# Rework of how the softmax shift rows reach the transposed queries in the causal attention: a vector-engine block transpose and SBUF-to-SBUF DMAs replace the second PE transpose, with a four-slot `qT` and a new sync-engine schedule

A Trainium2 kernel in raw Bass, reviewed for correctness before it was run.

## The reference

~~~python
import numpy as np
import jax
import jax.numpy as jnp
def _softmax(x, axis=-1):
    return jax.nn.softmax(x, axis=axis)
def _gelu(x):
    return jax.nn.gelu(x, approximate=True)
def _silu(x):
    return jax.nn.silu(x)
def _sigmoid(x):
    return jax.nn.sigmoid(x)
def _layernorm(x, axis=-1, eps=1e-05):
    m = jnp.mean(x, axis=axis, keepdims=True)
    v = jnp.var(x, axis=axis, keepdims=True)
    return (x - m) / jnp.sqrt(v + eps)
def _scatter_add(tgt, idx, src, axis=0):
    return tgt.at[idx].add(src)
def _segment_sum(src, seg, n):
    return jax.ops.segment_sum(src, seg, n)
kernel_name = 'mk_seq_postln_d1_jaxref_r8_4de9b0'
def setup_inputs(seed: int=0):
    np.random.seed(seed)
    _w = jnp.asarray
    def _L0_attn_setup():
        import jax, jax.numpy as jnp
        import numpy as np
        B, N, DIM = (4, 128, 128)
        HEADS, DH = (16, 64)
        INNER = HEADS * DH
        PROJ_H = max(16, DH // 8)
        TOP_K = 32
        TEMP = 1.0
        SCALE = DH ** (-0.5)
        LN_EPS = 1e-05
        def _soma_gate(token_feat, ln_g, ln_b, w1, b1, w2, b2):
            mu = token_feat.mean(axis=-1, keepdims=True)
            var = token_feat.var(axis=-1, keepdims=True)
            H = (token_feat - mu) * jax.lax.rsqrt(var + LN_EPS) * ln_g + ln_b
            h = jax.nn.gelu(H @ w1.T + b1, approximate=False)
            scores = (h @ w2.T + b2)[..., 0]
            scores = scores / (TEMP + 1e-12)
            topk_vals, topk_idx = jax.lax.top_k(scores, TOP_K)
            b_idx = jnp.arange(scores.shape[0])[:, None]
            scores = jnp.full_like(scores, -1000000000.0).at[b_idx, topk_idx].set(topk_vals)
            return jax.nn.sigmoid(scores)
        key = jax.random.key(seed)
        ks = jax.random.split(key, 9)
        s = 0.02
        return {'x': jax.random.normal(ks[0], (B, N, DIM), dtype=jnp.float32), 'w_qkv': jax.random.normal(ks[1], (3 * INNER, DIM), dtype=jnp.float32) * s, 'w_out': jax.random.normal(ks[2], (DIM, INNER), dtype=jnp.float32) * s, 'b_out': jnp.zeros((DIM,), dtype=jnp.float32), 'ln_g': jnp.ones((DH,), dtype=jnp.float32), 'ln_b': jnp.zeros((DH,), dtype=jnp.float32), 'w1': jax.random.normal(ks[3], (PROJ_H, DH), dtype=jnp.float32) * s, 'b1': jnp.zeros((PROJ_H,), dtype=jnp.float32), 'w2': jax.random.normal(ks[4], (1, PROJ_H), dtype=jnp.float32) * s, 'b2': jnp.zeros((1,), dtype=jnp.float32)}
    _L0_attn_in = _L0_attn_setup()
    def _L0_ffn_setup():
        import jax, jax.numpy as jnp
        import numpy as np
        EMB = 128
        HEADS = 16
        SEQ = 256
        LATENT = 64
        N_EXP = 8
        TOP_K = 2
        EXP_DIM = 256
        BATCH = 2
        EPS = 1e-06
        def _rmsnorm(x, g):
            return x * jax.lax.rsqrt(jnp.mean(x * x, axis=-1, keepdims=True) + EPS) * g
        def _mla(h, Wq, Wdkv, Wuk, Wuv, Wo):
            B, S, D = h.shape
            hd = D // HEADS
            q = (h @ Wq).reshape(B, S, HEADS, hd)
            c = h @ Wdkv
            k = (c @ Wuk).reshape(B, S, HEADS, hd)
            v = (c @ Wuv).reshape(B, S, HEADS, hd)
            scores = jnp.einsum('bqhd,bkhd->bhqk', q, k) / jnp.sqrt(jnp.asarray(hd, h.dtype))
            causal = jnp.tril(jnp.ones((S, S), bool))
            scores = jnp.where(causal, scores, jnp.asarray(-1000000000.0, h.dtype))
            a = jax.nn.softmax(scores, axis=-1)
            out = jnp.einsum('bhqk,bkhd->bqhd', a, v).reshape(B, S, D)
            return out @ Wo
        def _moe(h, gate_w, w1, w2):
            B, S, D = h.shape
            t = h.reshape(B * S, D)
            logits = t @ gate_w
            top_v, top_i = jax.lax.top_k(logits, TOP_K)
            gates = jax.nn.softmax(top_v, axis=-1)
            T = t.shape[0]
            combine = jnp.zeros((T, N_EXP), t.dtype).at[jnp.arange(T)[:, None], top_i].add(gates)
            hid = jax.nn.silu(jnp.einsum('td,edh->teh', t, w1))
            ye = jnp.einsum('teh,ehd->ted', hid, w2)
            out = jnp.einsum('te,ted->td', combine, ye)
            return out.reshape(B, S, D)
        key = jax.random.key(seed)
        ks = jax.random.split(key, 12)
        s = 0.02
        return {'x': jax.random.normal(ks[0], (BATCH, SEQ, EMB), jnp.float32), 'g1': jnp.ones((EMB,), jnp.float32), 'Wq': jax.random.normal(ks[1], (EMB, EMB), jnp.float32) * s, 'Wdkv': jax.random.normal(ks[2], (EMB, LATENT), jnp.float32) * s, 'Wuk': jax.random.normal(ks[3], (LATENT, EMB), jnp.float32) * s, 'Wuv': jax.random.normal(ks[4], (LATENT, EMB), jnp.float32) * s, 'Wo': jax.random.normal(ks[5], (EMB, EMB), jnp.float32) * s, 'g2': jnp.ones((EMB,), jnp.float32), 'gate_w': jax.random.normal(ks[6], (EMB, N_EXP), jnp.float32) * s, 'w1': jax.random.normal(ks[7], (N_EXP, EMB, EXP_DIM), jnp.float32) * s, 'w2': jax.random.normal(ks[8], (N_EXP, EXP_DIM, EMB), jnp.float32) * s}
    _L0_ffn_in = _L0_ffn_setup()
    _d = {'L0_attn_x': _L0_attn_in['x'], 'L0_attn_w_qkv': _L0_attn_in['w_qkv'], 'L0_attn_w_out': _L0_attn_in['w_out'], 'L0_attn_b_out': _L0_attn_in['b_out'], 'L0_attn_ln_g': _L0_attn_in['ln_g'], 'L0_attn_ln_b': _L0_attn_in['ln_b'], 'L0_attn_w1': _L0_attn_in['w1'], 'L0_attn_b1': _L0_attn_in['b1'], 'L0_attn_w2': _L0_attn_in['w2'], 'L0_attn_b2': _L0_attn_in['b2'], 'L0_ffn_g1': _L0_ffn_in['g1'], 'L0_ffn_Wq': _L0_ffn_in['Wq'], 'L0_ffn_Wdkv': _L0_ffn_in['Wdkv'], 'L0_ffn_Wuk': _L0_ffn_in['Wuk'], 'L0_ffn_Wuv': _L0_ffn_in['Wuv'], 'L0_ffn_Wo': _L0_ffn_in['Wo'], 'L0_ffn_g2': _L0_ffn_in['g2'], 'L0_ffn_gate_w': _L0_ffn_in['gate_w'], 'L0_ffn_w1': _L0_ffn_in['w1'], 'L0_ffn_w2': _L0_ffn_in['w2']}
    _x0 = _d['L0_attn_x']
    _d['L0_attn_x'] = jax.random.normal(jax.random.fold_in(jax.random.key(seed), 1), (8, 512, 128), dtype=_x0.dtype)
    del _x0
    return _d
def reference(L0_attn_x, L0_attn_w_qkv, L0_attn_w_out, L0_attn_b_out, L0_attn_ln_g, L0_attn_ln_b, L0_attn_w1, L0_attn_b1, L0_attn_w2, L0_attn_b2, L0_ffn_g1, L0_ffn_Wq, L0_ffn_Wdkv, L0_ffn_Wuk, L0_ffn_Wuv, L0_ffn_Wo, L0_ffn_g2, L0_ffn_gate_w, L0_ffn_w1, L0_ffn_w2):
    def _L0_attn_ref(x, w_qkv, w_out, b_out, ln_g, ln_b, w1, b1, w2, b2):
        import jax, jax.numpy as jnp
        import numpy as np
        B, N, DIM = (4, 128, 128)
        HEADS, DH = (16, 64)
        INNER = HEADS * DH
        PROJ_H = max(16, DH // 8)
        TOP_K = 32
        TEMP = 1.0
        SCALE = DH ** (-0.5)
        LN_EPS = 1e-05
        def _soma_gate(token_feat, ln_g, ln_b, w1, b1, w2, b2):
            mu = token_feat.mean(axis=-1, keepdims=True)
            var = token_feat.var(axis=-1, keepdims=True)
            H = (token_feat - mu) * jax.lax.rsqrt(var + LN_EPS) * ln_g + ln_b
            h = jax.nn.gelu(H @ w1.T + b1, approximate=False)
            scores = (h @ w2.T + b2)[..., 0]
            scores = scores / (TEMP + 1e-12)
            topk_vals, topk_idx = jax.lax.top_k(scores, TOP_K)
            b_idx = jnp.arange(scores.shape[0])[:, None]
            scores = jnp.full_like(scores, -1000000000.0).at[b_idx, topk_idx].set(topk_vals)
            return jax.nn.sigmoid(scores)
        Bx, Nx, _ = x.shape
        qkv = x @ w_qkv.T
        q, k, v = jnp.split(qkv, 3, axis=-1)
        to_heads = lambda t: t.reshape(Bx, Nx, HEADS, DH).transpose(0, 2, 1, 3)
        q, k, v = (to_heads(q), to_heads(k), to_heads(v))
        dots = jnp.einsum('bhid,bhjd->bhij', q, k) * SCALE
        q_mean = q.mean(axis=1)
        gate = _soma_gate(q_mean, ln_g, ln_b, w1, b1, w2, b2)
        dots = dots * (gate[:, None, :, None] * gate[:, None, None, :])
        attn = jax.nn.softmax(dots, axis=-1)
        out = jnp.einsum('bhij,bhjd->bhid', attn, v)
        out = out.transpose(0, 2, 1, 3).reshape(Bx, Nx, INNER)
        return out @ w_out.T + b_out
    def _L0_ffn_ref(x, g1, Wq, Wdkv, Wuk, Wuv, Wo, g2, gate_w, w1, w2):
        import jax, jax.numpy as jnp
        import numpy as np
        EMB = 128
        HEADS = 16
        SEQ = 256
        LATENT = 64
        N_EXP = 8
        TOP_K = 2
        EXP_DIM = 256
        BATCH = 2
        EPS = 1e-06
        def _rmsnorm(x, g):
            return x * jax.lax.rsqrt(jnp.mean(x * x, axis=-1, keepdims=True) + EPS) * g
        def _mla(h, Wq, Wdkv, Wuk, Wuv, Wo):
            B, S, D = h.shape
            hd = D // HEADS
            q = (h @ Wq).reshape(B, S, HEADS, hd)
            c = h @ Wdkv
            k = (c @ Wuk).reshape(B, S, HEADS, hd)
            v = (c @ Wuv).reshape(B, S, HEADS, hd)
            scores = jnp.einsum('bqhd,bkhd->bhqk', q, k) / jnp.sqrt(jnp.asarray(hd, h.dtype))
            causal = jnp.tril(jnp.ones((S, S), bool))
            scores = jnp.where(causal, scores, jnp.asarray(-1000000000.0, h.dtype))
            a = jax.nn.softmax(scores, axis=-1)
            out = jnp.einsum('bhqk,bkhd->bqhd', a, v).reshape(B, S, D)
            return out @ Wo
        def _moe(h, gate_w, w1, w2):
            B, S, D = h.shape
            t = h.reshape(B * S, D)
            logits = t @ gate_w
            top_v, top_i = jax.lax.top_k(logits, TOP_K)
            gates = jax.nn.softmax(top_v, axis=-1)
            T = t.shape[0]
            combine = jnp.zeros((T, N_EXP), t.dtype).at[jnp.arange(T)[:, None], top_i].add(gates)
            hid = jax.nn.silu(jnp.einsum('td,edh->teh', t, w1))
            ye = jnp.einsum('teh,ehd->ted', hid, w2)
            out = jnp.einsum('te,ted->td', combine, ye)
            return out.reshape(B, S, D)
        x = x + _mla(_rmsnorm(x, g1), Wq, Wdkv, Wuk, Wuv, Wo)
        x = x + _moe(_rmsnorm(x, g2), gate_w, w1, w2)
        return x
    x = L0_attn_x
    x = _layernorm(x + _L0_attn_ref(x, L0_attn_w_qkv, L0_attn_w_out, L0_attn_b_out, L0_attn_ln_g, L0_attn_ln_b, L0_attn_w1, L0_attn_b1, L0_attn_w2, L0_attn_b2), axis=-1)
    x = _layernorm(x + _L0_ffn_ref(x, L0_ffn_g1, L0_ffn_Wq, L0_ffn_Wdkv, L0_ffn_Wuk, L0_ffn_Wuv, L0_ffn_Wo, L0_ffn_g2, L0_ffn_gate_w, L0_ffn_w1, L0_ffn_w2), axis=-1)
    return x
_drawn_inputs = setup_inputs
def setup_inputs(seed=0):
    import zlib
    import numpy as np
    out = dict(_drawn_inputs(seed))
    spreads = {'L0_attn_b_out': (0.0, 0.1),
     'L0_attn_ln_g': (1.0, 0.6),
     'L0_attn_ln_b': (0.0, 0.8),
     'L0_attn_b1': (0.0, 0.8),
     'L0_ffn_g1': (1.0, 0.6),
     'L0_ffn_g2': (1.0, 0.6)}
    factors = {'L0_attn_w_qkv': 8.0,
     'L0_attn_w_out': 8.0,
     'L0_attn_w1': 8.0,
     'L0_attn_w2': 8.0,
     'L0_ffn_Wq': 8.0,
     'L0_ffn_Wdkv': 8.0,
     'L0_ffn_Wuk': 8.0,
     'L0_ffn_Wuv': 8.0,
     'L0_ffn_Wo': 8.0,
     'L0_ffn_gate_w': 4.802,
     'L0_ffn_w1': 4.219,
     'L0_ffn_w2': 4.203}
    for name, (base, spread) in spreads.items():
        noise = np.random.default_rng([zlib.crc32(name.encode()), seed]).standard_normal(out[name].shape)
        drawn = base * np.exp(spread * noise) if base else spread * noise
        out[name] = jnp.asarray(drawn.astype(out[name].dtype))
    for name, factor in factors.items():
        out[name] = (out[name] * factor).astype(out[name].dtype)
    return out
~~~

## The kernel before

This version passed the check below.

Parts that the change does not touch are left out, as marked.

~~~python
from contextlib import ExitStack
import numpy as np
import concourse.bass as bass
from concourse import mybir
ALU = mybir.AluOpType
ACT = mybir.ActivationFunctionType
AX = mybir.AxisListType.X
F32 = mybir.dt.float32
F32R = mybir.dt.float32r
BF16 = mybir.dt.bfloat16
NEG_MAX = float(np.finfo(np.float32).min)
ds = bass.ds
B, T, D = 8, 512, 128
P = 128
C = T // P
NC = B * C
H, DH = 16, 64
INNER = H * DH
NI = INNER // P
HALF = T // 2
TOPK = 32
HB = P // TOPK
NH = B // HB
GH = 16
LN_EPS = 1e-5
RMS_EPS = 1e-6
MH, MD = 16, 8
LAT = 64
NG = MH // 4
R = 32
SHIFT = 3 * MD
NE, EH = 8, 256
BIG = -1e30
ROUNDS_FROM = 6
WARM, IN_GATE, IN_SELECT, IN_SPREAD, IN_SOFTMAX, ROWS_EARLY = 7, 10, 5, 2, 5, 2
WEIGHTED = [slice(0, 10), slice(10, 16)]
class Chain:
    def __init__(self, eng, sem):
        self.eng, self.sem, self.n, self.base = eng, sem, 0, 0
    def __call__(self, ins):
        self.n += 1
        ins.then_inc(self.sem, 1)
        self.eng.wait_ge(self.sem, self.base + self.n)
def head_at(k):
    return 2 * (k % (H // 2)) + k // (H // 2)
def gated_attention(nc, keep, x, xT, wqkvT, woutT, b_out, ln_g, ln_b, w1gT, b1g, w2gT, b2g):
    X, ident, SR, delta = keep["X"], keep["ident"], keep["SR"], keep["delta"]
    ctx = ExitStack()
    with ctx:
        def sb(name, shape, dt=F32):
            return ctx.enter_context(nc.sbuf_tensor(name, shape, dt))
        def sem(name):
            return ctx.enter_context(nc.semaphore(name))
        XT, WQKV, Xg, Xc = (keep[n] for n in ("XT", "WQKV", "Xg", "Xc"))
        WOUT = keep["WOUT"]
# ... lines 56 to 86 left out
        GR = sb("GR", [P, NC, 2 * TOPK + 1])
# ... lines 88 to 91 left out
        BDT = room[:, 4:8, :].rearrange("p k (q t) -> p (k q) t", t=P)
# ... lines 93 to 95 left out
        bank = [ctx.enter_context(nc.psum_tensor(f"a{i}", [P, 512], F32)) for i in range(8)]
# ... lines 97 to 341 left out
        def _(act):
            A = nc.scalar.activation
# ... lines 344 to 421 left out
        def _(dve):
            V_ = nc.vector
# ... lines 424 to 486 left out
            for g in range(2):
                dve.wait_ge(qk_ps, 2 * g + 1)
                V_.tensor_scalar(QK0[:, 4 * g:4 * g + 4, :], bank[g][:, :].rearrange("p (k t) -> p k t", k=4),
                                 DH ** -0.5, None, ALU.mult).then_inc(q_sb, 1)
            m, e_, total, r, u = (mx[:, k, :] for k in range(5))
            for odd in range(2):
                heads = slice(NI * odd, NI * odd + NI)
                src = bank[2 * odd][:, 0:NI * TOPK].rearrange("p (k t) -> p k t", t=TOPK)
                dve.wait_ge(s_ps, odd + 1)
                own(V_.tensor_reduce(m[:, heads], src, AX, ALU.max))
                V_.tensor_scalar(m[:, heads], m[:, heads], 0.0, None, ALU.max).then_inc(m_ready, 1)
                dve.wait_ge(m_ready, odd + 1)
                V_.tensor_tensor(S0[:, heads, :], src, m[:, heads].unsqueeze(2).broadcast_to([P, NI, TOPK]),
                                 ALU.subtract).then_inc(s_shift, 1)
            dve.wait_ge(bdT_zero, 1)
            for odd in range(2):
# ... lines 503 to 527 left out
SCORES = [(cs, p) for cs in ((0, 1), (2,), (3,)) for p in (0, 1)]
WEIGHTS = [(kcs, p) for kcs in ((0,), (1,), (2, 3)) for p in (1, 0)]
SCORE_STEPS, WEIGHT_STEPS = len(SCORES), len(WEIGHTS)
SLOTS = NG * WEIGHT_STEPS
AHEAD = 10
IN_SLOT = {"weight": 0.05, "score": 0.25, "maximum": 0.25, "unit": 0.95}
GATE_AT, SUM_AT, ADD_AT = 1.2, 0.91, 2.22
UNITS = {"usual": (13, 1.0, 3), 6: (13, 1.0, 3), 7: (14.5, 1.0, 4)}
SELECT_AT = (1.7, 5.0, 5.7, 6.21)
VALUE_AT = (4.0, 6.7, 7.5, 7.5)
OF_GROUP = {"keys": -12.05, "queries": -13.2, "shift": -4.1, "again": -3.35, "values": -5.6}
OF_BATCH = {
    ("next", 0): -38.2, ("nextT", 0): -31.5, ("qkv", 0): -29.6, ("parts", 0): -29.59, ("qkv", 1): -29.6,
    ("parts", 1): -29.59, ("qkv", 2): -27.3, ("parts", 2): -27.29, ("qkv", 3): -26.6, ("parts", 3): -26.59,
    ("turn", 0): 8.6, ("turn", 1): 14.6, ("turn", 2): 23.95, ("turn", 3): 26.95, ("attnT", 0): 29.65,
    ("project", 0): 30.8, ("statistics", 0): 30.96, ("moments", 0): 31.4, ("root", 0): 31.61, ("scale", 0): 32.6,
    ("residuals", 0): 38.76, ("tokensT", 0): 35.7, ("split", 0): 36.86, ("logits", 0): 36.9, ("rank", 0): 36.46,
    ("compare", 0): 37.75, ("combine", 0): 40.31, ("norm", 0): 64.85, ("norm root", 0): 65.76,
    ("result", 0): 67.1,
}
OF_SECOND = {
# ... lines 549 to 551 left out
OF_LAST = {
# ... lines 553 to 558 left out
NORMAL = {"apply": 0.0, "deviations": 1.0, "variances": 1.8, "first root": 1.81, "offset": 3.0, "normalize": 3.01}
EARLY = {0: -41.35, 1: -21.75}
NORMALIZE_EARLY = {0: 9.5, 1: -1.0}
NORMAL_FROM = {2: 2.7, 3: 13.7, 4: 22.7, 5: 52.7, 6: 57.7, 7: 94.7}
OTHER_HALF = {
# ... lines 564 to 567 left out
}
UNREAD_AT = [
    -40.11, -40.1, -37.69, -36.7, -34.98, -34.9, -33.39, -32.2, -30.99, -30.0, -24.7, -23.98, -20.98, -16.2, -13.06,
    -9.2, -7.19, -7.06, -5.2, -1.2, -1.19, -0.7, -0.2, -0.19, 0.02, 0.02, 1.02, 3.02, 4.02, 4.3, 5.52, 6.02, 7.02,
    7.02, 9.02, 9.02, 11.94, 12.02, 13.02, 14.02, 15.02, 15.02, 16.02, 18.02, 19.02, 22.02, 23.52, 24.94, 25.02,
    27.02, 28.02, 31.02, 31.52, 31.52, 32.02, 36.02, 37.02, 37.52, 39.02, 44.94, 56.02, 67.8, 91.94, 162.8, 164.02
]
OFFSET_EARLY = -8.9
ROWS_FROM, ROWS_PITCH = -11.5, 1.5
IN_TURN = ("rest", "apply", "half parts", "half scores", "half outputs", "half delta", "turn", "attnT", "project", "tokensT", "logits", "again", "keys", "queries", "nextT", "qkv", "hidden",
           "down")
BANKS = 3
def expert_units(lead):
    units = []
    for e in range(NE):
        upto = 2 * NE if e == NE - 2 else min(2 * NE, 2 * e + lead)
        units += [("hidden", k) for k in range(sum(u[0] == "hidden" for u in units), upto)] + [("down", e)]
    return units
def steps_in_order():
    steps = []
    def put(place, what, b, n):
        steps.append((place, what, b, n))
    for b in range(B):
# ... lines 591 to 618 left out
        if b >= ROWS_EARLY:
            put(ROWS_FROM + ROWS_PITCH * (b - ROWS_EARLY), "rows", b, 0)
        for what, at in NORMAL.items():
            if what == "normalize" and b in EARLY:
                put(NORMALIZE_EARLY[b], what, b, 0)
            elif what == "offset" and b == 1:
                put(OFFSET_EARLY, what, b, 0)
            else:
                put((EARLY[b] if b in EARLY else NORMAL_FROM[b]) + at, what, b, 0)
    for (what, n), at in OTHER_HALF.items():
        put(at, what, 0, n)
    for i, at in enumerate(UNREAD_AT):
        put(at, "unread", 0, i)
    return [step for place, *step in sorted(steps, key=lambda step: step[0])]
def causal_attention_and_experts(nc, keep, out):
    X, ident, identb, maskb = keep["X"], keep["ident"], keep["identb"], keep["maskb"]
    qs, ks, mhalf, SR, delta = (keep[n] for n in ("qs", "ks", "mhalf", "SR", "delta"))
    wqkv, wo, va, late = (keep[n] for n in ("wqkv", "wo", "va", "late"))
    WOUT, QK1, V1, S1, BDT1, OT1 = (keep[n] for n in ("WOUT", "QK1", "V1", "S1", "BDT1", "OT1"))
    w1h, w1l, wexp2, wgate = (keep[n] for n in ("w1h", "w1l", "wexp2", "wgate"))
    ctx = ExitStack()
    with ctx:
        def sb(name, shape, dt=F32):
            return ctx.enter_context(nc.sbuf_tensor(name, shape, dt))
        def sem(name):
            return ctx.enter_context(nc.semaphore(name))
        st1, mv1 = sb("st1", [P, 2, C, 6]), sb("mv1", [P, 2, C, 2])
        ve1, rs1 = sb("ve1", [P, 2, 2, C]), sb("rs1", [P, 4, 2, C])
        both, spare = sb("both", [P, C]), sb("spare2", [P, C])
        spare3 = sb("spare3", [P, 1])
        rv1, off1 = sb("rv1", [P, 2, C]), sb("off1", [P, 4, C])
        xr = sb("xr", [P, C, D])
        xrT = sb("xrT", [P, T])
        qT = sb("qT", [P, 2, T], F32R)
        qT2 = sb("qT2", [P, 2, T], F32R)
        kT = sb("kT", [P, NG, T], F32R)
        top = sb("top", [P, 2, C, 4])
        prob, WQKV, Xg, Xc = (keep[n] for n in ("prob", "WQKV", "Xg", "Xc"))
        oT = keep["oT"]
        rden = sb("rden", [P, NG, C, 4])
        attn = sb("attn", [P, C, D])
        attnT = sb("attnT", [P, T])
        hid = late[:, 0:4, :].rearrange("p (a k) t -> p a k t", a=2)
        tanh = late[:, 4:6, :]
# ... lines 663 to 678 left out
        psS = ctx.enter_context(nc.psum_tensor("psS", [P, 2, 512], F32))
        psW = ctx.enter_context(nc.psum_tensor("psW", [P, 2, 512], F32))
        psV = ctx.enter_context(nc.psum_tensor("psV", [P, 512], F32))
        turns = [ctx.enter_context(nc.psum_tensor(f"turn{k}", [P, 512], F32)) for k in range(BANKS)]
# ... lines 683 to 693 left out
        def is_full(*step):
            return full[bank_of[step][0]]
        def is_free(*step):
            return free[bank_of[step][0]]
        def wait_full(eng, *step):
            eng.wait_ge(is_full(*step), bank_of[step][1] + 1)
        def wait_free(eng, *step):
            eng.wait_ge(is_free(*step), bank_of[step][1] + 1)
        def scores_in(b, n):
            return psW if b == 0 and n < AHEAD and n % 2 else psS
        def scores_used(b, n):
            return n - 1 if b == 0 and n < AHEAD else NG * SCORE_STEPS * b + n
        def wait(eng, name, count):
            if count > 0:
                eng.wait_ge(s[name], count)
        out_v = out.rearrange("b (c p) d -> p (b c) d", p=P)
        block = ctx.enter_context(nc.Block())
        @block.sync
        def _(sp):
            rows = slice(HB, 2 * HB)
            sp.wait_ge(keep["base_out"][1], 16)
            sp.dma_start(keep["base_all"][:, rows, :], keep["rows"][rows, :].unsqueeze(0).broadcast_to([P, HB, D])
                         ).then_inc(keep["base_in"][1], 16)
            for b in range(B):
                sp.wait_ge(s["out_ready"], b + 1)
                if b == B - 1:
                    sp.wait_ge(s["rest_ready"], 1)
                sp.dma_start(out_v[:, C * b:C * b + C, :], outb[:, :, :]).then_inc(s["out_done"], 16)
            sp.wait_ge(s["out_done"], 16 * B)
        @block.gpsimd
        def _(pool):
            own = Chain(pool, s["own_pool"])
            for what, b, n in order:
                if what == "rows":
                    pool.wait_ge(keep["base_in"][b // HB], 16)
                    xb = X[:, C * b:C * b + C, :]
                    pool.tensor_tensor(xb, xb, keep["base_all"][:, b, :].unsqueeze(1).broadcast_to([P, C, D]),
# ... lines 731 to 741 left out
                elif what == "next":
                    pool.wait_ge(s["x_ready"], b + 1 if b > 1 else 1)
                    pool.wait_ge(s["rs1_ready"], b + 1)
                    if b:
                        wait_full(pool, "nextT", b - 1, 0)
                    pool.tensor_tensor(xr[:, :, :], X[:, C * b:C * b + C, :],
                                       rs1[:, b % 4, 1, :].unsqueeze(2).broadcast_to([P, C, D]),
                                       ALU.mult).then_inc(s["xr_ready"], 1)
                elif what == "values":
                    wait_free(pool, "qkv", b, C - 1)
                    wait(pool, "pv_done", C * (NG * (b - 1) + n + 1))
                    pool.tensor_copy(va[:, :, 4 * n:4 * n + 4, 0:MD],
                                     vstage[:, b % 2, :, 4 * MD * n:4 * MD * n + 4 * MD].rearrange(
# ... lines 755 to 759 left out
                elif what == "scale":
                    pool.wait_ge(s["r2_ready"], b + 1)
                    if b:
                        wait_full(pool, "tokensT", b - 1, 0)
                    pool.tensor_tensor(t[:, :, :], x2[:, :, :], r2[:, :].unsqueeze(2).broadcast_to([P, C, D]),
                                       ALU.mult).then_inc(s["t_ready"], 1)
                elif what == "residuals":
                    wait_free(pool, "project", b, 0)
                    wait(pool, "out_ready", b - 1)
                    pool.tensor_tensor(acc[:, b % 2, :, :], X[:, C * b:C * b + C, :], x2[:, :, :],
                                       ALU.add).then_inc(s["both_ready"], 1)
# ... lines 771 to 790 left out
        def _(pe):
            mm, tr = nc.tensor.matmul, nc.tensor.transpose
            for place, step in enumerate(order):
# ... lines 794 to 820 left out
                elif what == "half scores":
                    if n == 0:
                        for i in range(4):
                            wait_free(pe, "half parts", 0, i)
                    rows = slice(DH * n, DH * n + DH)
                    for i in range(NI):
# ... lines 827 to 831 left out
                elif what == "half outputs":
                    pe.wait_ge(s["half_T"], 2)
                    for i in range(4, 6):
                        wait_free(pe, "half parts", 0, i)
                    for k in range(H):
                        h = head_at(k)
# ... lines 838 to 842 left out
                elif what == "half delta":
                    for i in range(2):
                        wait_free(pe, "half outputs", 0, i)
                    for i in range(NI):
                        last = mm(into[:, 0:D], OT1[:, i, :], WOUT[:, i, :], start=(i == 0), stop=(i == NI - 1))
# ... lines 848 to 854 left out
                        last = tr(into[:, P * c:P * c + P], xr[:, c, :], ident[:, :])
                    last.then_inc(is_full(*step), 1)
                elif what == "qkv":
                    if b == 0 and n == 0:
                        pe.wait_ge(s["xrT_first"], 1)
                    elif n == (0 if b else C // 2):
                        wait_free(pe, "nextT", b, 0)
                    mm(into[:, 0:3 * D], xrT[:, P * n:P * n + P], wqkv[:, :], start=True,
                       stop=True).then_inc(is_full(*step), 1)
                elif what in ("keys", "queries", "again"):
                    stack = ks if what == "keys" else qs
                    if what == "again":
                        pe.wait_ge(s["shift_ready"], NG * b + n + 1)
                    elif n == 0:
                        for c in range(C):
                            wait_free(pe, "qkv", b, c)
                    for c in range(C):
                        last = tr(into[:, P * c:P * c + P],
                                  stack[:, b % 2, c, 4 * n:4 * n + 4, :].rearrange("p h r -> p (h r)").bitcast(F32),
                                  ident[:, :])
                    last.then_inc(is_full(*step), 1)
                elif what == "turn":
                    pe.wait_ge(s["oT_sb"], NG * b + n + 1)
                    for c in range(C):
                        last = tr(into[:, P * c:P * c + P], oT[:, n, P * c:P * c + P], ident[:, :])
                    last.then_inc(is_full(*step), 1)
                elif what == "attnT":
                    for g in range(NG):
                        wait_free(pe, "turn", b, g)
                    for c in range(C):
                        last = tr(into[:, P * c:P * c + P], attn[:, c, :], ident[:, :])
                    last.then_inc(is_full(*step), 1)
                elif what == "project":
                    wait_free(pe, "attnT", b, 0)
                    for c in range(C):
                        last = mm(into[:, D * c:D * c + D], attnT[:, P * c:P * c + P], wo[:, :], start=True,
# ... lines 891 to 897 left out
                elif what == "logits":
                    wait_free(pe, "tokensT", b, 0)
                    for c in range(C):
                        last = mm(into[:, NE * c:NE * c + NE], tT[:, P * c:P * c + P], wgate[:, :], start=True,
# ... lines 902 to 910 left out
                elif what == "down":
                    for k in range(2):
                        wait_free(pe, "hidden", b, 2 * n + k)
                    for c in range(C // 2 if (b, n) == (B - 1, NE - 1) else C):
                        for k in range(2):
# ... lines 916 to 924 left out
                elif what == "score":
# ... lines 926 to 928 left out
                    if i == 0:
                        wait_free(pe, "queries", b, g)
                        wait_free(pe, "keys", b, g)
                    wait(pe, "max_ready", scores_used(b, n))
                    for i, c in enumerate(cs):
                        keys = max(P * (c + 1), HALF)
                        for j in range(2):
                            row = R * (2 * p + j)
                            last = mm(scores_in(b, n)[:, j, HALF * i:HALF * i + keys],
                                      qT[row:row + SHIFT, u % 2, P * c:P * c + P], kT[row:row + SHIFT, g, 0:keys],
                                      start=True, stop=True, tile_position=(row, 0))
                    last.then_inc(s["s_ps"], 1)
                elif what == "weight":
                    g, i = divmod(n, WEIGHT_STEPS)
                    u = NG * b + g
                    kcs, p = WEIGHTS[i]
                    if i == 0:
                        wait_free(pe, "again", b, g)
                    if u == 0 and i == 0:
                        wait(pe, "max_ready", AHEAD)
                    wait(pe, "exp_ready", WEIGHT_STEPS * u + i)
                    for i, kc in enumerate(kcs):
                        q0 = min(P * kc, HALF)
                        for j in range(2):
                            row = R * (2 * p + j)
                            last = mm(psW[:, j, HALF * i:HALF * i + T - q0],
                                      kT[row:row + SHIFT + 2, g, P * kc:P * kc + P],
                                      qT2[row:row + SHIFT + 2, u % 2, q0:T], start=True, stop=True,
                                      tile_position=(row, 0))
                    last.then_inc(s["st_ps"], 1)
                elif what == "value":
                    g, kc = divmod(n, C)
                    pe.wait_ge(s["masked"], NG * C * b + n + 1)
                    if kc == 0:
                        pe.wait_ge(s["v_placed"], NG * b + g + 1)
                        wait(pe, "oT_sb", NG * b + g)
                    for a in range(4):
                        last = mm(psV[R * a:R * a + R, P * kc:T], va[:, kc, 4 * g + a, :],
                                  prob[:, kc, a, P * kc:T], start=(kc == 0), stop=(kc == C - 1),
                                  tile_position=(0, R * a))
                    last.then_inc(s["pv_done"], 1)
        @block.scalar
        def _(act):
            A = nc.scalar.activation
            for what, b, n in order:
                u = NG * b + n
                if what in ("nextT", "attnT", "tokensT", "keys", "queries", "again"):
                    wait_full(act, what, b, n)
                    src = bank(what, b, n)
                if what == "normalize":
                    act.wait_ge(s["off1_ready"], b + 1)
                    if b == 0:
                        act.wait_ge(s["xr_first"], C)
                    for c in range(C):
                        last = A(X[:, C * b + c, :], X[:, C * b + c, :], ACT.Identity, bias=off1[:, b % 4, c:c + 1],
                                 scale=rs1[:, b % 4, 0, c:c + 1])
                    last.then_inc(s["x_ready"], 1)
                elif what == "half parts":
                    wait_full(act, what, 0, n)
                    if n < 4:
                        A(QK1[:, 4 * n:4 * n + 4, :], bank(what, 0, n)[:, :].rearrange("p (k t) -> p k t", k=4), ACT.Copy,
                          scale=DH ** -0.5 if n < 2 else 1.0).then_inc(is_free(what, 0, n), 1)
                    else:
                        A(V1[:, 512 * (n - 4):512 * (n - 4) + 512], bank(what, 0, n)[:, :],
                          ACT.Copy).then_inc(is_free(what, 0, n), 1)
                elif what == "half exponentials":
                    for i in range(2):
                        wait_free(act, "half scores", 0, i)
                    A(mh[:, 1, :], mh[:, 0, :], ACT.Exp, scale=-1.0).then_inc(s["half_em"], 1)
                    A(S1, S1, ACT.Exp).then_inc(s["half_exp"], 1)
                elif what == "half outputs":
                    wait_full(act, "half outputs", 0, n)
                    A(OT1[:, 4 * n:4 * n + 4, :], bank("half outputs", 0, n)[:, :].rearrange("p (k t) -> p k t", k=4),
                      ACT.Copy).then_inc(is_free("half outputs", 0, n), 1)
                elif what == "first root" and b == 0:
                    act.wait_ge(s["both_var"], 1)
                    A(both[:, :], ve1[:, 0, 1, :], ACT.Sqrt).then_inc(s["both_root"], 1)
                elif what == "nextT" and b == 0:
                    A(xrT[:, 0:HALF], src[:, 0:HALF], ACT.Copy).then_inc(s["xrT_first"], 1)
                    A(xrT[:, HALF:T], src[:, HALF:T], ACT.Copy).then_inc(is_free(what, b, n), 1)
                elif what == "nextT":
                    A(xrT[:, :], src[:, :], ACT.Copy).then_inc(is_free(what, b, n), 1)
                elif what == "parts":
                    wait_full(act, "qkv", b, n)
                    src = bank("qkv", b, n)
                    q, k = (src[:, D * i:D * i + D].rearrange("p (h m) -> p h m", m=MD).unsqueeze(
# ... lines 1015 to 1021 left out
                    if n == 0:
                        wait(act, "v_placed", NG * (b - 1))
                    if b:
                        A(vstage[:, b % 2, n, :], src[:, 2 * D:3 * D], ACT.Copy).then_inc(s["high_ready"], 1)
                elif what == "attnT":
                    A(attnT[:, :], src[:, :], ACT.Copy).then_inc(is_free(what, b, n), 1)
                elif what == "keys":
                    wait(act, "st_ps", WEIGHT_STEPS * (u - 3))
                    A(kT[:, n, :], src[:, :], ACT.Copy).then_inc(is_free(what, b, n), 1)
                elif what == "queries":
                    wait(act, "s_ps", SCORE_STEPS * (u - 1))
                    A(qT[:, u % 2, :], src[:, :], ACT.Copy).then_inc(is_free(what, b, n), 1)
                elif what == "again":
                    wait(act, "st_ps", WEIGHT_STEPS * (u - 1))
                    A(qT2[:, u % 2, :], src[:, :], ACT.Copy).then_inc(is_free(what, b, n), 1)
                elif what == "tokensT":
                    if b:
                        wait_full(act, "hidden", b - 1, 2 * NE - 1)
                    A(tTh[:, :], src[:, :], ACT.Copy)
                    A(tT[:, :], src[:, :], ACT.Copy).then_inc(is_free(what, b, n), 1)
                elif what == "combine":
                    act.wait_ge(s["lg_shift"], b + 1)
                    A(ex[:, :, :], lgx[:, :, :], ACT.Exp).then_inc(s["lg_exp"], 1)
                elif what == "hidden":
                    if b or n >= 2:
                        before = 2 * NE * b + n - 2
                        wait_free(act, "hidden", before // (2 * NE), before % (2 * NE))
                    wait_full(act, "hidden", b, n)
                    A(tanh[:, n % 2, :], bank("hidden", b, n)[:, :], ACT.Tanh, scale=0.5).then_inc(s["tanh_ready"], 1)
                    if (b, n) == (B - 1, 2 * NE - 1):
                        A(spare3[:, :], keep["eps"][:, :], ACT.Sqrt)
# ... lines 1053 to 1055 left out
                elif what == "moments":
                    wait_free(act, "project", b, 0)
                    wait(act, "r2_ready", b)
                    for c in range(C):
                        last = A(junk[:, c, :], x2[:, c, :], ACT.Square, scale=D ** -0.5, accum_out=ms2[:, c:c + 1])
                    last.then_inc(s["ms2_ready"], 1)
                elif what == "result":
                    act.wait_ge(s["off3_ready"], b + 1)
                    wait(act, "out_done", 16 * b)
                    for c in range(C if b < B - 1 else 1):
                        last = A(outb[:, c, :], acc[:, b % 2, c, :], ACT.Identity, bias=off3[:, c:c + 1],
                                 scale=rs3[:, c:c + 1])
                    last.then_inc(s["out_ready"], 1)
                elif what == "heads":
                    act.wait_ge(s["pv_done"], C * (u + 1))
                    if u == 0:
                        act.wait_ge(s["rows_ready"], B - ROWS_EARLY)
                    if b:
                        wait_full(act, "turn", b - 1, n)
                    A(oT[:, n, :], psV[:, :], ACT.Copy).then_inc(s["oT_sb"], 1)
                elif what == "weight":
                    g, i = divmod(n, WEIGHT_STEPS)
                    kcs, p = WEIGHTS[i]
                    wait(act, "pv_done", C * (NG * b + g - 1) + kcs[-1] + 1)
                    act.wait_ge(s["st_ps"], WEIGHT_STEPS * NG * b + n + 1)
                    if len(kcs) == 2:
                        into = prob[:, kcs[0]:kcs[0] + 2, 2 * p:2 * p + 2, HALF:T].rearrange("p k j t -> p j k t")
                        src = psW[:, :, :].rearrange("p j (k t) -> p j k t", k=2)
                    else:
                        into = prob[:, kcs[0], 2 * p:2 * p + 2, P * kcs[0]:T]
                        src = psW[:, :, 0:T - P * kcs[0]]
                    A(into, src, ACT.Exp).then_inc(s["exp_ready"], 1)
        @block.vector
        def _(dve):
            V = nc.vector
            own = Chain(dve, s["own_dve"])
            for what, b, n in order:
# ... lines 1093 to 1129 left out
                elif what == "offset":
                    if b == 0:
                        dve.wait_ge(s["both_root"], 1)
                        own(V.reciprocal(both[:, :], both[:, :]))
                        for c in range(C):
                            V.tensor_scalar(xr[:, c, :], X[:, c, :], mv1[:, 0, c, 0:1], both[:, c:c + 1], ALU.subtract,
                                            ALU.mult).then_inc(s["xr_first"], 1)
                    dve.wait_ge(s["rs1_ready"], b + 1)
                    V.scalar_tensor_tensor(out=off1[:, b % 4, :], in0=mv1[:, b % 2, :, 0], scalar=-1.0,
                                           in1=rs1[:, b % 4, 0, :], op0=ALU.mult,
                                           op1=ALU.mult).then_inc(s["off1_ready"], 1)
                elif what == "half scores":
                    heads = slice(NI * n, NI * n + NI)
                    src = bank("half scores", 0, n)[:, 0:NI * TOPK].rearrange("p (k t) -> p k t", t=TOPK)
                    wait_full(dve, "half scores", 0, n)
                    own(V.tensor_reduce(mh[:, 0, heads], src, AX, ALU.max))
                    own(V.tensor_scalar(mh[:, 0, heads], mh[:, 0, heads], 0.0, None, ALU.max))
                    V.tensor_tensor(S1[:, heads, :], src, mh[:, 0, heads].unsqueeze(2).broadcast_to([P, NI, TOPK]),
                                    ALU.subtract).then_inc(is_free("half scores", 0, n), 1)
                elif what == "half sums":
                    dve.wait_ge(s["half_em"], 1)
# ... lines 1151 to 1163 left out
                elif what == "half delta":
                    wait_full(dve, "half delta", 0, 0)
                    V.tensor_copy(delta[:, 1, :], bank("half delta", 0, 0)[:, 0:D]).then_inc(is_free("half delta", 0, 0), 1)
                elif what == "maximum":
                    g, i = divmod(n, SCORE_STEPS)
                    u = NG * b + g
                    cs, p = SCORES[i]
                    dve.wait_ge(s["s_ps"], SCORE_STEPS * u + i + 1)
                    for i, c in enumerate(cs):
                        for j in range(2):
                            at = scores_in(b, n)[:, j, HALF * i:HALF * i + P * (c + 1)]
                            last = V.tensor_tensor_reduce(at, at, maskb[:, T - P * (c + 1):T], 1.0,
                                                          BIG, ALU.add, ALU.max, top[:, u % 2, c, 2 * p + j:2 * p + j + 1])
                    last.then_inc(s["max_ready"], 1)
                elif what == "shift":
                    u = NG * b + n
                    dve.wait_ge(s["max_ready"], SCORE_STEPS * (u + 1))
                    high, low = (qs[:, b % 2, :, 4 * n:4 * n + 4, SHIFT + i] for i in range(2))
                    own(V.tensor_scalar(high, top[:, u % 2, :, :], -1.0, None, ALU.mult))
                    V.scalar_tensor_tensor(out=low, in0=top[:, u % 2, :, :], scalar=-1.0, in1=high.bitcast(F32),
                                           op0=ALU.mult, op1=ALU.subtract).then_inc(s["shift_ready"], 1)
                elif what == "turn":
                    wait_full(dve, "turn", b, n)
                    if b and n == 0:
                        wait_full(dve, "attnT", b - 1, 0)
                    src = bank("turn", b, n)[:, :].rearrange("p (c h r) -> p c h r", c=C, r=R)
                    own(V.reciprocal(rden[:, n, :, :], src[:, :, :, MD]))
                    V.tensor_tensor(attn[:, :, 4 * MD * n:4 * MD * n + 4 * MD].rearrange("p c (h m) -> p c h m", m=MD),
                                    src[:, :, :, 0:MD], rden[:, n, :, :].unsqueeze(3).broadcast_to([P, C, 4, MD]),
                                    ALU.mult).then_inc(is_free("turn", b, n), 1)
                elif what == "statistics":
                    wait_full(dve, "project", b, 0)
                    wait(dve, "both_ready", b)
                    V.tensor_tensor(x2[:, :, :], X[:, C * b:C * b + C, :],
                                    bank("project", b, 0)[:, :].rearrange("p (c d) -> p c d", d=D),
                                    ALU.add).then_inc(is_free("project", b, 0), 1)
                elif what == "split":
                    wait_free(dve, "tokensT", b, 0)
                    V.tensor_tensor(tTl[:, :], tT[:, :], tTh[:, :].bitcast(F32),
                                    ALU.subtract).then_inc(s["tT_split"], 1)
                elif what == "rank":
                    wait_full(dve, "logits", b, 0)
                    V.tensor_copy(lg[:, :, :], bank("logits", b, 0)[:, 0:C * NE].rearrange("p (c e) -> p c e", e=NE)
                                  ).then_inc(is_free("logits", b, 0), 1)
                    wait_free(dve, "logits", b, 0)
                    for c in range(C):
                        last = V.max(best[:, c, :], lg[:, c, :])
                    own(last)
                    V.tensor_tensor(lgx[:, :, :], lg[:, :, :], best[:, :, 0:1].broadcast_to([P, C, NE]),
                                    ALU.subtract).then_inc(s["lg_shift"], 1)
                    own(V.memset(best[:, :, 2:NE], NEG_MAX))
                elif what == "compare":
# ... lines 1216 to 1218 left out
                elif what == "combine":
# ... lines 1220 to 1224 left out
                    V.tensor_tensor(comb[:, :, :], rank[:, :, :],
                                    wrec[:, :].unsqueeze(2).broadcast_to([P, C, NE]),
                                    ALU.mult).then_inc(s["comb_ready"], 1)
                elif what == "gate":
                    e, k = divmod(n, 2)
                    dve.wait_ge(s["tanh_ready"], 2 * NE * b + n + 1)
                    if k == 0 and (b or e >= 2):
                        wait_full(dve, "down", b if e >= 2 else b - 1, (e - 2) % NE)
                    V.scalar_tensor_tensor(out=hid[:, e % 2, k, :], in0=tanh[:, n % 2, :], scalar=1.0,
                                           in1=bank("hidden", b, n)[:, :], op0=ALU.add,
# ... lines 1235 to 1288 left out
INPUTS = ["x", "xT", "wqkvT", "woutT", "b_out", "ln_g", "ln_b", "w1gT", "b1g", "w2gT", "b2g"]
def program(nc, ins, out):
    with ExitStack() as ctx:
        def sb(name, shape, dt=F32):
            return ctx.enter_context(nc.sbuf_tensor(name, shape, dt))
        keep = {
# ... lines 1295 to 1313 left out
            "base_out": [ctx.enter_context(nc.semaphore(f"base_out{n}")) for n in range(NH)],
            "base_in": [ctx.enter_context(nc.semaphore(f"base_in{n}")) for n in range(NH)],
# ... lines 1316 to 1332 left out
        keep["rows"] = nc.dram_tensor("base_rows", (B, D), F32, kind="Internal").ap()
# ... lines 1334 to 1341 left out
def kernel(**inputs):
# ... lines 1343 to 1346 left out
    laid = {
# ... lines 1348 to 1352 left out
        "ln_g": np.tile(a["attn_ln_g"], 2).reshape(P, 1),
        "ln_b": np.tile(a["attn_ln_b"], 2).reshape(P, 1),
        "w1gT": a["attn_w1"].T,
        "b1g": np.tile(a["attn_b1"], B).reshape(P, 1),
        "w2gT": np.tile(a["attn_w2"][0], B).reshape(P, 1),
# ... lines 1358 to 1371 left out
    for name, v in laid.items():
        arrays[f"in_{name}"] = v = np.ascontiguousarray(v)
        ins[name] = nc.dram_tensor(f"in_{name}", v.shape, mybir.dt.from_np(v.dtype), kind="ExternalInput").ap()
    out = nc.dram_tensor("out", tokens.shape, F32, kind="ExternalOutput").ap()
# ... lines 1376 to 1379 left out
~~~

## The change

The softmax shift (minus the row maximum, split into a high and a low part) used to be written into `qs`. The whole query stack was then transposed a second time on TensorE into `qT2`. Now the shift goes into a small `[P, 32]` tile, VectorE transposes it in 32×32 blocks, and eight small DMAs per head group place it in rows `SHIFT` and `SHIFT + 1` of each 32-row band of `qT`. The "again" step with its PE transposes, PSUM turn and ScalarE copy disappears, and `qT` is kept in four slots to serve both scores and weights. The sync engine follows the common step order, with "ship" steps for the output.

~~~diff
--- before.py
+++ after.py
@@ -28,8 +28,9 @@
 LAT = 64
 NG = MH // 4
 R = 32
 SHIFT = 3 * MD
+SHIFT_MOVES = 2 * HB
 NE, EH = 8, 256
 BIG = -1e30
 ROUNDS_FROM = 6
 WARM, IN_GATE, IN_SELECT, IN_SPREAD, IN_SOFTMAX, ROWS_EARLY = 7, 10, 5, 2, 5, 2
@@ -534,9 +535,9 @@
 GATE_AT, SUM_AT, ADD_AT = 1.2, 0.91, 2.22
 UNITS = {"usual": (13, 1.0, 3), 6: (13, 1.0, 3), 7: (14.5, 1.0, 4)}
 SELECT_AT = (1.7, 5.0, 5.7, 6.21)
 VALUE_AT = (4.0, 6.7, 7.5, 7.5)
-OF_GROUP = {"keys": -12.05, "queries": -13.2, "shift": -4.1, "again": -3.35, "values": -5.6}
+OF_GROUP = {"keys": -12.05, "queries": -13.2, "shift": -4.1, "values": -5.6}
 OF_BATCH = {
     ("next", 0): -38.2, ("nextT", 0): -31.5, ("qkv", 0): -29.6, ("parts", 0): -29.59, ("qkv", 1): -29.6,
     ("parts", 1): -29.59, ("qkv", 2): -27.3, ("parts", 2): -27.29, ("qkv", 3): -26.6, ("parts", 3): -26.59,
     ("turn", 0): 8.6, ("turn", 1): 14.6, ("turn", 2): 23.95, ("turn", 3): 26.95, ("attnT", 0): 29.65,
@@ -573,9 +574,9 @@
     27.02, 28.02, 31.02, 31.52, 31.52, 32.02, 36.02, 37.02, 37.52, 39.02, 44.94, 56.02, 67.8, 91.94, 162.8, 164.02
 ]
 OFFSET_EARLY = -8.9
 ROWS_FROM, ROWS_PITCH = -11.5, 1.5
-IN_TURN = ("rest", "apply", "half parts", "half scores", "half outputs", "half delta", "turn", "attnT", "project", "tokensT", "logits", "again", "keys", "queries", "nextT", "qkv", "hidden",
+IN_TURN = ("rest", "apply", "half parts", "half scores", "half outputs", "half delta", "turn", "attnT", "project", "tokensT", "logits", "keys", "queries", "nextT", "qkv", "hidden",
            "down")
 BANKS = 3
 def expert_units(lead):
     units = []
@@ -624,8 +625,10 @@
             elif what == "offset" and b == 1:
                 put(OFFSET_EARLY, what, b, 0)
             else:
                 put((EARLY[b] if b in EARLY else NORMAL_FROM[b]) + at, what, b, 0)
+    for place, what, b, n in [step for step in steps if step[1] == "result"]:
+        put(place + (1.5 if b < B - 1 else 0.0), "ship", b, n)
     for (what, n), at in OTHER_HALF.items():
         put(at, what, 0, n)
     for i, at in enumerate(UNREAD_AT):
         put(at, "unread", 0, i)
@@ -648,10 +651,11 @@
         spare3 = sb("spare3", [P, 1])
         rv1, off1 = sb("rv1", [P, 2, C]), sb("off1", [P, 4, C])
         xr = sb("xr", [P, C, D])
         xrT = sb("xrT", [P, T])
-        qT = sb("qT", [P, 2, T], F32R)
-        qT2 = sb("qT2", [P, 2, T], F32R)
+        qT = sb("qT", [P, 4, T], F32R)
+        shift = sb("shift", [P, 2, TOPK])
+        shiftT = sb("shiftT", [P, 2, TOPK])
         kT = sb("kT", [P, NG, T], F32R)
         top = sb("top", [P, 2, C, 4])
         prob, WQKV, Xg, Xc = (keep[n] for n in ("prob", "WQKV", "Xg", "Xc"))
         oT = keep["oT"]
@@ -705,21 +709,33 @@
             return n - 1 if b == 0 and n < AHEAD else NG * SCORE_STEPS * b + n
         def wait(eng, name, count):
             if count > 0:
                 eng.wait_ge(s[name], count)
+        shift_in = [sem(f"shift_in{k}") for k in range(2)]
         out_v = out.rearrange("b (c p) d -> p (b c) d", p=P)
         block = ctx.enter_context(nc.Block())
         @block.sync
         def _(sp):
             rows = slice(HB, 2 * HB)
             sp.wait_ge(keep["base_out"][1], 16)
             sp.dma_start(keep["base_all"][:, rows, :], keep["rows"][rows, :].unsqueeze(0).broadcast_to([P, HB, D])
                          ).then_inc(keep["base_in"][1], 16)
-            for b in range(B):
-                sp.wait_ge(s["out_ready"], b + 1)
-                if b == B - 1:
-                    sp.wait_ge(s["rest_ready"], 1)
-                sp.dma_start(out_v[:, C * b:C * b + C, :], outb[:, :, :]).then_inc(s["out_done"], 16)
+            for what, b, n in order:
+                if what == "shift":
+                    u = NG * b + n
+                    sp.wait_ge(s["shift_ready"], u + 1)
+                    wait_free(sp, "queries", b, n)
+                    for i in range(2):
+                        into = qT[SHIFT + i:P:R, u % 4, :].bitcast(F32).rearrange("h (c q) -> h c q", c=C)
+                        for a in range(HB):
+                            sp.dma_start(into[:, :, TOPK * a:TOPK * a + TOPK],
+                                         shiftT[TOPK * a + 16 * i:TOPK * a + 16 * i + 16, u % 2, :]
+                                         ).then_inc(shift_in[u % 2], 16)
+                elif what == "ship":
+                    sp.wait_ge(s["out_ready"], b + 1)
+                    if b == B - 1:
+                        sp.wait_ge(s["rest_ready"], 1)
+                    sp.dma_start(out_v[:, C * b:C * b + C, :], outb[:, :, :]).then_inc(s["out_done"], 16)
             sp.wait_ge(s["out_done"], 16 * B)
         @block.gpsimd
         def _(pool):
             own = Chain(pool, s["own_pool"])
@@ -860,13 +876,11 @@
                     elif n == (0 if b else C // 2):
                         wait_free(pe, "nextT", b, 0)
                     mm(into[:, 0:3 * D], xrT[:, P * n:P * n + P], wqkv[:, :], start=True,
                        stop=True).then_inc(is_full(*step), 1)
-                elif what in ("keys", "queries", "again"):
+                elif what in ("keys", "queries"):
                     stack = ks if what == "keys" else qs
-                    if what == "again":
-                        pe.wait_ge(s["shift_ready"], NG * b + n + 1)
-                    elif n == 0:
+                    if n == 0:
                         for c in range(C):
                             wait_free(pe, "qkv", b, c)
                     for c in range(C):
                         last = tr(into[:, P * c:P * c + P],
@@ -934,17 +948,17 @@
                         keys = max(P * (c + 1), HALF)
                         for j in range(2):
                             row = R * (2 * p + j)
                             last = mm(scores_in(b, n)[:, j, HALF * i:HALF * i + keys],
-                                      qT[row:row + SHIFT, u % 2, P * c:P * c + P], kT[row:row + SHIFT, g, 0:keys],
+                                      qT[row:row + SHIFT, u % 4, P * c:P * c + P], kT[row:row + SHIFT, g, 0:keys],
                                       start=True, stop=True, tile_position=(row, 0))
                     last.then_inc(s["s_ps"], 1)
                 elif what == "weight":
                     g, i = divmod(n, WEIGHT_STEPS)
                     u = NG * b + g
                     kcs, p = WEIGHTS[i]
                     if i == 0:
-                        wait_free(pe, "again", b, g)
+                        pe.wait_ge(shift_in[u % 2], 16 * SHIFT_MOVES * (u // 2 + 1))
                     if u == 0 and i == 0:
                         wait(pe, "max_ready", AHEAD)
                     wait(pe, "exp_ready", WEIGHT_STEPS * u + i)
                     for i, kc in enumerate(kcs):
@@ -952,9 +966,9 @@
                         for j in range(2):
                             row = R * (2 * p + j)
                             last = mm(psW[:, j, HALF * i:HALF * i + T - q0],
                                       kT[row:row + SHIFT + 2, g, P * kc:P * kc + P],
-                                      qT2[row:row + SHIFT + 2, u % 2, q0:T], start=True, stop=True,
+                                      qT[row:row + SHIFT + 2, u % 4, q0:T], start=True, stop=True,
                                       tile_position=(row, 0))
                     last.then_inc(s["st_ps"], 1)
                 elif what == "value":
                     g, kc = divmod(n, C)
@@ -971,9 +985,9 @@
         def _(act):
             A = nc.scalar.activation
             for what, b, n in order:
                 u = NG * b + n
-                if what in ("nextT", "attnT", "tokensT", "keys", "queries", "again"):
+                if what in ("nextT", "attnT", "tokensT", "keys", "queries"):
                     wait_full(act, what, b, n)
                     src = bank(what, b, n)
                 if what == "normalize":
                     act.wait_ge(s["off1_ready"], b + 1)
@@ -1028,13 +1042,10 @@
                 elif what == "keys":
                     wait(act, "st_ps", WEIGHT_STEPS * (u - 3))
                     A(kT[:, n, :], src[:, :], ACT.Copy).then_inc(is_free(what, b, n), 1)
                 elif what == "queries":
-                    wait(act, "s_ps", SCORE_STEPS * (u - 1))
-                    A(qT[:, u % 2, :], src[:, :], ACT.Copy).then_inc(is_free(what, b, n), 1)
-                elif what == "again":
-                    wait(act, "st_ps", WEIGHT_STEPS * (u - 1))
-                    A(qT2[:, u % 2, :], src[:, :], ACT.Copy).then_inc(is_free(what, b, n), 1)
+                    wait(act, "st_ps", WEIGHT_STEPS * (u - 3))
+                    A(qT[:, u % 4, :], src[:, :], ACT.Copy).then_inc(is_free(what, b, n), 1)
                 elif what == "tokensT":
                     if b:
                         wait_full(act, "hidden", b - 1, 2 * NE - 1)
                     A(tTh[:, :], src[:, :], ACT.Copy)
@@ -1177,12 +1188,16 @@
                     last.then_inc(s["max_ready"], 1)
                 elif what == "shift":
                     u = NG * b + n
                     dve.wait_ge(s["max_ready"], SCORE_STEPS * (u + 1))
-                    high, low = (qs[:, b % 2, :, 4 * n:4 * n + 4, SHIFT + i] for i in range(2))
-                    own(V.tensor_scalar(high, top[:, u % 2, :, :], -1.0, None, ALU.mult))
-                    V.scalar_tensor_tensor(out=low, in0=top[:, u % 2, :, :], scalar=-1.0, in1=high.bitcast(F32),
-                                           op0=ALU.mult, op1=ALU.subtract).then_inc(s["shift_ready"], 1)
+                    if u >= 2:
+                        dve.wait_ge(shift_in[u % 2], 16 * SHIFT_MOVES * (u // 2))
+                    parts = shift[:, u % 2, :].rearrange("p (i h c) -> p c h i", i=2, c=C)
+                    high, low = parts[:, :, :, 0], parts[:, :, :, 1]
+                    own(V.tensor_scalar(high.bitcast(F32R), top[:, u % 2, :, :], -1.0, None, ALU.mult))
+                    own(V.scalar_tensor_tensor(out=low.bitcast(F32R), in0=top[:, u % 2, :, :], scalar=-1.0, in1=high,
+                                               op0=ALU.mult, op1=ALU.subtract))
+                    V.transpose(shiftT[:, u % 2, :], shift[:, u % 2, :]).then_inc(s["shift_ready"], 1)
                 elif what == "turn":
                     wait_full(dve, "turn", b, n)
                     if b and n == 0:
                         wait_full(dve, "attnT", b - 1, 0)
~~~

## The check

The check is the build for the chip, then a run in the instruction-level simulator with its race detector on. The run must end, and the outputs must be finite and agree with the reference within bounds. The ways it can end:

A. it passes
B. a data race: two accesses to the same memory (SBUF, PSUM or DRAM) that nothing orders, a PSUM bank conflict among them
C. a semaphore race: a wait that different increments can meet, or an increment or clear that is not ordered with a wait and can change what the wait sees
D. deadlock or hang: instructions wait on each other for ever, whether the build finds the cycle, the simulator stops, or the run times out
E. NaN or inf turns up in an output or on the way
F. wrong values: finite, but they differ from the reference by more than the check allows
G. a read of memory that was never written or still holds another tile's data, or an access out of bounds
H. the build refuses the kernel: no space, an operand or instruction that the hardware rules do not allow, or a check of the builder such as low-precision accumulation
I. the chip stops the program with an error

## The review, before the run

**Layout.** `parts` indexes the 32 columns as 16i + 4h + c, and high and low together fill all 32, so the transpose reads nothing unwritten. After block transposition, `shiftT[32a + 16i + 4h + c, t]` holds token 32a + t of chunk c, head h. The source slice `TOPK*a + 16*i … +16` therefore runs (h, c, t). The destination `qT[SHIFT + i:P:R]` is partitions 24+i, 56+i, 88+i, 120+i, viewed `h c q` and cut at `TOPK * a`, which is also (h, c, t). The weight matmul reads rows `row … row + SHIFT + 2`, so both rows land correctly.

**`shift_in` counts.** 2 × 4 = 8 DMAs of 16 make 128 per unit u. PE waits for 128·(u//2 + 1). DVE, before unit u, waits for 128·(u//2), which is all of u−2 on that parity. Unit u+2 cannot be issued until u has fully landed, so no partial sum can satisfy a wait. The final value is 2048.

**`shift` and `shiftT` reuse.** The DVE wait on u−2's DMAs covers the read of `shiftT`. Those DMAs waited on `shift_ready`, so the old transpose has finished reading `shift`. Both arithmetic ops before the transpose go through `own`.

**`qT` slots.**
- Write by ACT against DMA: `wait_free(sp, "queries", b, n)` puts the DMA after the whole-slot copy.
- DMA against scores of the same unit: `shift_ready` follows `max_ready`, which follows every score.
- Reuse: `wait(act, "st_ps", WEIGHT_STEPS * (u - 3))` means all weights of u−4 are finished. PE had waited on `shift_in` and run the scores first, so DMA writes and both kinds of read precede the copy.
- The eight DMAs touch disjoint bytes.

**Deadlock.** The ACT wait for unit u sits at 6u−13.2, and weights of u−4 end near 6u−19. SP takes shift u at 6u−4.1 and PE needs it at about 6u. "ship" comes 1.5 after "result", or directly after it by stable sort for the last batch. A shift held behind a ship needs only steps already passed. SP's initial wait on `base_out[1]` was already needed by Pool's "rows" steps for batches 4 to 7, from place −8.5. That is before the first shift.

**PSUM turns.** Removing "again" moves each step's three-back user earlier or leaves it alone. PE had already waited for that user at or before the same place, so no new cycle arises.

**Old `qs` columns.** Nobody writes `SHIFT` and `SHIFT + 1` there any more. "queries" already read them before any shift in the passing version, so they were initialised.

**Numerics.** Both parts are still rounded by an F32R output, as in `qs`. The transpose and an uncast DMA move bits unchanged.

**Doubtful places.**
- The DMA pairs a `[4, 4, 32]` destination with a `[16, 32]` source. The Trainium skill's DMA page describes each side as its own access pattern, with the engine count dividing both slow dims (here 4), so unequal splits look expressible. It also says only dim 0 may step partitions. As written both sides obey that, but a builder that split the source's 16 partitions into 4×4 would not.
- `qT` is F32R for the matmul while the DMA writes an F32 view. `.bitcast(F32)` avoids the cast that the same page allows only on GpSimd. A check that every producer of an F32R operand rounds would object, although the bits are already rounded.
- SBUF: `qT` with four slots equals the old `qT` plus `qT2` at 8 KiB per partition. `shift` and `shiftT` add 256 B per partition each.

The least trusted place is the `sp.dma_start(into[…], shiftT[…])` call: unequal shapes, stepped partitions and a bitcast F32R destination. If anything fails, the build refusing that call is likeliest.

A 0.68, B 0.05, C 0.02, D 0.03, E 0.01, F 0.04, G 0.02, H 0.14, I 0.01

Forecast: A.

## The result

The version passed the check. It also gave the right result on a Trainium2 chip.

## Why

The check passed with the race detector on, and the chip gave the right result. No run shows the kernel with one of these lines removed, so each slip below is reasoned from the code and not run.

**Landing of the eight DMAs.** Each unit (batch b, group n, `u = NG * b + n`) issues 2 × 4 DMAs of 16, so 128 increments go to `shift_in[u % 2]`. `SHIFT_MOVES = 2 * HB` is 8, and PE waits with `pe.wait_ge(shift_in[u % 2], 16 * SHIFT_MOVES * (u // 2 + 1))`. That count is everything issued so far on that parity. Unit u+2 cannot add to it early, because DVE first waits for `16 * SHIFT_MOVES * (u // 2)` before it produces that unit's shift. With one semaphore for both parities, this DVE wait would not by itself keep increments of u+1 out of the count for u; only the order of steps on PE could.

**Reuse of `shift` and `shiftT`.** The same DVE wait covers both tiles. The DMAs of u−2 read `shiftT` only after `shift_ready`, which the transpose increments, so both the transpose and the DMAs are finished. Without `if u >= 2:` and its wait, nothing on DVE would name those DMAs. The order would then rest on PE, which waits for the `shift_in` of u−2 near 6u−12, ahead of the scores of u if these start `AHEAD` = 10 steps before their weights.

**Order within DVE.** `high` and `low` are each wrapped in `own` before `V.transpose`. The Trainium skill's page on VectorE perf modes says that a same-engine read after write is not safe without a semaphore. Leaving the second operation outside `own` could let the transpose read old values.

**Four slots of `qT`.** The weight matmuls now read `qT`, so a slot stays in use until the weights of its unit end. ACT waits with `wait(act, "st_ps", WEIGHT_STEPS * (u - 3))`, which covers every weight step up to u−4. By the place tables, "queries" of u stands near 6u−13.2 and the weights of u−4 end near 6u−19.

Two slots, with the steps placed as they are, would have failed. The holder is the weight steps of u−2, which begin near 6u−12. The waiter is ACT's "queries" step, which stands earlier in the order. ACT would wait for all of those steps, while every step after the first needs exponentials of u−2 that ACT computes only after that wait.

**Write against write in `qT`.** The DMA must land after ACT's copy of the whole slot. `wait_free(sp, "queries", b, n)` says so directly. The order also follows from `shift_ready`, `max_ready`, `s_ps` and PE's own `wait_free(pe, "queries", b, g)`.

**Sync engine order.** Output DMAs became "ship" steps within the common order. In the old loop SP first waited for `out_ready`. Shift moves placed after that loop would have left SP waiting for batch 0's output, while PE, earlier in the order, waited for `shift_in` that only SP can supply.

**Layout.** Columns 16i + 4h + c become rows of each 32-row block. The source rows `TOPK * a + 16 * i` and the destination cut at `TOPK * a` both run over head, chunk and token. A swap of `h` and `c` in `parts` would keep every shape and give wrong values.

**Precision.** The outputs are still typed F32R through `bitcast(F32R)`. If `high` were left unrounded, `low` would be zero and the split would carry nothing.

**Not settled.** The lines that place steps and assign turn banks are partly left out, so the absence of cycles rests partly on the run. The gain in time is not shown.

## On a chip

A simulator pass alone leaves open how the chip's DMA handles a destination of four stepped partitions against a source of sixteen, and how the 16 semaphore increments arrive. The Trainium skill's DMA page says the partition comes from dim 0 only and that only the full count means all data has landed; the code obeys both, and the chip run reported above gave the right result.

## The review in hindsight

The forecast was right. The step that decided it was the count on `shift_in`: "Unit u+2 cannot be issued until u has fully landed, so no partial sum can satisfy a wait." It ties PE's wait and the reuse of `shift` and `shiftT` to one DVE line.

The `qT` reuse was also closed by numbers, with weights of u−4 ending before "queries" of u. The layout was traced index by index through the transpose.

The place named as least trusted, the `sp.dma_start(into[…], shiftT[…])` call, was accepted by the build and gave right values. The 0.14 on a refusal matched what could not be settled by reading: unequal shapes and a bitcast F32R destination.

One small point is that the review credits `wait_free(sp, "queries", b, n)` with ordering the DMA after ACT's copy. The chain through `shift_ready`, `max_ready` and the scores, which the review lists in its next line, already gives that order.

## What to carry to other kernels

When DMAs replace an engine's copy, count every increment and check that each wait asks for all that has been issued on its semaphore, with the next issue on it held back until then. When two buffers become one, let the reuse wait follow the last of all the readers, and check that the waiting engine does not stand ahead of work it must itself do for them. When an in-order queue gets a second kind of work, place both kinds in the common order, and check that no wait for one kind stands ahead of work of the other kind on which it depends; a wait still holds back everything behind it in the queue.
